# Multi-buffered context chunk loads in spare accumulator rows, with x-ahead, chunk-split and down-projection steps rescheduled

A Trainium2 kernel in raw Bass, reviewed for correctness before it was run.

## The reference

~~~python
import numpy as np
import jax
import jax.numpy as jnp
def _softmax(x, axis=-1):
    return jax.nn.softmax(x, axis=axis)
def _gelu(x):
    return jax.nn.gelu(x, approximate=True)
def _silu(x):
    return jax.nn.silu(x)
def _sigmoid(x):
    return jax.nn.sigmoid(x)
def _layernorm(x, axis=-1, eps=1e-05):
    m = jnp.mean(x, axis=axis, keepdims=True)
    v = jnp.var(x, axis=axis, keepdims=True)
    return (x - m) / jnp.sqrt(v + eps)
def _scatter_add(tgt, idx, src, axis=0):
    return tgt.at[idx].add(src)
def _segment_sum(src, seg, n):
    return jax.ops.segment_sum(src, seg, n)
kernel_name = 'mk_flamingo_gated_d1_seqx_r4_ab5aec'
def setup_inputs(seed: int=0):
    np.random.seed(seed)
    _w = jnp.asarray
    def _rec_inputs():
        import jax
        import jax.numpy as jnp
        _rk = jax.random.key(seed)
        x = -0.0003929 + 0.9999 * jax.random.normal(jax.random.fold_in(_rk, 1), (4, 512, 512), jnp.float32)
        _lenS = 512 - jax.random.randint(jax.random.fold_in(_rk, 7), (4,), 0, max(1, 512 // 4) + 1, jnp.int32)
        _lenS2 = 1024 - jax.random.randint(jax.random.fold_in(_rk, 8), (4,), 0, max(1, 1024 // 4) + 1, jnp.int32)
        _ctx_2048P = jax.random.normal(jax.random.fold_in(_rk, 11), (4, 16, 512), jnp.float32)
        _ctx_2048c = jax.random.dirichlet(jax.random.fold_in(_rk, 511), 0.3 * jnp.ones((16,), jnp.float32), (4, 1024))
        _ctx_2048t = jnp.einsum('bsk,bkd->bsd', _ctx_2048c, _ctx_2048P)
        _ctx_2048t = _ctx_2048t * jax.lax.rsqrt(jnp.mean(jnp.square(_ctx_2048t)) + 1e-12) * 0.953939
        ctx_2048 = -0.000514642 + 1.00011 * (_ctx_2048t + 0.3 * jax.random.normal(jax.random.fold_in(_rk, 611), (4, 1024, 512), jnp.float32))
        _g = jax.random.normal(jax.random.fold_in(_rk, 9001), (2, 1), jnp.float32)
        _g = jnp.sign(_g) * jnp.maximum(jnp.abs(_g), 1.0) + (_g == 0) * 1.0
        g_xattn = _g[0]
        g_ffn = _g[1]
        return (x, ctx_2048, g_xattn, g_ffn)
    x, ctx_2048, g_xattn, g_ffn = _rec_inputs()
    def _L0_xattn_setup():
        import jax, jax.numpy as jnp
        import numpy as np
        NUM_HEADS = 16
        def _qdq(x):
            s = jnp.maximum(jnp.max(jnp.abs(x), axis=-1, keepdims=True) / 127.0, 1e-08)
            return jnp.clip(jnp.round(x / s), -127.0, 127.0) * s
        key = jax.random.key(seed)
        ks = jax.random.split(key, 8)
        B, N, M, D = (2, 1024, 128, 512)
        w_std = 0.02
        return {'x': jax.random.normal(ks[0], (B, N, D), jnp.float32), 'cond': jax.random.normal(ks[1], (B, M, D), jnp.float32), 'wq': jax.random.normal(ks[2], (D, D), jnp.float32) * w_std, 'bq': jax.random.normal(ks[3], (D,), jnp.float32) * w_std, 'wkv': jax.random.normal(ks[4], (2 * D, D), jnp.float32) * w_std, 'bkv': jax.random.normal(ks[5], (2 * D,), jnp.float32) * w_std, 'wp': jax.random.normal(ks[6], (D, D), jnp.float32) * w_std, 'bp': jax.random.normal(ks[7], (D,), jnp.float32) * w_std}
    _L0_xattn_all = _L0_xattn_setup()
    _L0_xattn_in = {k: v for k, v in _L0_xattn_all.items() if k in ('wq', 'bq', 'wkv', 'bkv', 'wp', 'bp')}
    del _L0_xattn_all
    def _L0_ffn_setup():
        import jax, jax.numpy as jnp
        import numpy as np
        B, S, H, I = (1, 64, 512, 1536)
        def _quantized_matmul(x, w, scale):
            wq = w.astype(jnp.float8_e4m3fn).astype(x.dtype)
            y = jnp.einsum('bsi,io->bso', x, wq)
            return y * scale
        key = jax.random.key(seed)
        ks = jax.random.split(key, 7)
        return {'x': jax.random.normal(ks[0], (B, S, H), dtype=jnp.float32), 'gate_w': jax.random.normal(ks[1], (H, I), dtype=jnp.float32) * 0.02, 'up_w': jax.random.normal(ks[2], (H, I), dtype=jnp.float32) * 0.02, 'down_w': jax.random.normal(ks[3], (I, H), dtype=jnp.float32) * 0.02, 'gate_scale': jax.random.uniform(ks[4], (I,), dtype=jnp.float32, minval=0.5, maxval=1.5), 'up_scale': jax.random.uniform(ks[5], (I,), dtype=jnp.float32, minval=0.5, maxval=1.5), 'down_scale': jax.random.uniform(ks[6], (H,), dtype=jnp.float32, minval=0.5, maxval=1.5)}
    _L0_ffn_all = _L0_ffn_setup()
    _L0_ffn_in = {k: v for k, v in _L0_ffn_all.items() if k in ('gate_w', 'up_w', 'down_w', 'gate_scale', 'up_scale', 'down_scale')}
    del _L0_ffn_all
    return {'x': x, 'ctx_2048': ctx_2048, 'g_xattn': g_xattn, 'g_ffn': g_ffn, 'L0_xattn_wq': _L0_xattn_in['wq'], 'L0_xattn_bq': _L0_xattn_in['bq'], 'L0_xattn_wkv': _L0_xattn_in['wkv'], 'L0_xattn_bkv': _L0_xattn_in['bkv'], 'L0_xattn_wp': _L0_xattn_in['wp'], 'L0_xattn_bp': _L0_xattn_in['bp'], 'L0_ffn_gate_w': _L0_ffn_in['gate_w'], 'L0_ffn_up_w': _L0_ffn_in['up_w'], 'L0_ffn_down_w': _L0_ffn_in['down_w'], 'L0_ffn_gate_scale': _L0_ffn_in['gate_scale'], 'L0_ffn_up_scale': _L0_ffn_in['up_scale'], 'L0_ffn_down_scale': _L0_ffn_in['down_scale']}
def reference(x, ctx_2048, g_xattn, g_ffn, L0_xattn_wq, L0_xattn_bq, L0_xattn_wkv, L0_xattn_bkv, L0_xattn_wp, L0_xattn_bp, L0_ffn_gate_w, L0_ffn_up_w, L0_ffn_down_w, L0_ffn_gate_scale, L0_ffn_up_scale, L0_ffn_down_scale):
    import jax
    import jax.numpy as jnp
    def _L0_xattn_ref(x, cond, wq, bq, wkv, bkv, wp, bp):
        import jax, jax.numpy as jnp
        import numpy as np
        NUM_HEADS = 16
        def _qdq(x):
            s = jnp.maximum(jnp.max(jnp.abs(x), axis=-1, keepdims=True) / 127.0, 1e-08)
            return jnp.clip(jnp.round(x / s), -127.0, 127.0) * s
        B, N, C = x.shape
        M = cond.shape[1]
        H = NUM_HEADS
        Dh = C // H
        q = _qdq(x) @ _qdq(wq).T + bq
        kv = cond @ wkv.T + bkv
        k, v = jnp.split(kv, 2, axis=-1)
        q = q.reshape(B, N, H, Dh)
        k = k.reshape(B, M, H, Dh)
        v = v.reshape(B, M, H, Dh)
        scale = 1.0 / np.sqrt(Dh)
        attn = jax.nn.softmax(jnp.einsum('bnhd,bmhd->bhnm', q, k) * scale, axis=-1)
        o = jnp.einsum('bhnm,bmhd->bnhd', attn, v).reshape(B, N, C)
        out = _qdq(o) @ _qdq(wp).T + bp
        return out
    def _L0_ffn_ref(x, gate_w, up_w, down_w, gate_scale, up_scale, down_scale):
        import jax, jax.numpy as jnp
        import numpy as np
        B, S, H, I = (1, 64, 512, 1536)
        def _quantized_matmul(x, w, scale):
            wq = w.astype(jnp.float8_e4m3fn).astype(x.dtype)
            y = jnp.einsum('bsi,io->bso', x, wq)
            return y * scale
        gate = jax.nn.silu(_quantized_matmul(x, gate_w, gate_scale))
        up = _quantized_matmul(x, up_w, up_scale)
        fuse = gate * up
        return _quantized_matmul(fuse, down_w, down_scale)
    x = x + jnp.tanh(g_xattn[0]) * _L0_xattn_ref(_layernorm(x, axis=-1), ctx_2048, L0_xattn_wq, L0_xattn_bq, L0_xattn_wkv, L0_xattn_bkv, L0_xattn_wp, L0_xattn_bp)
    x = x + jnp.tanh(g_ffn[0]) * _L0_ffn_ref(_layernorm(x, axis=-1), L0_ffn_gate_w, L0_ffn_up_w, L0_ffn_down_w, L0_ffn_gate_scale, L0_ffn_up_scale, L0_ffn_down_scale)
    return x
_drawn_inputs = setup_inputs
def setup_inputs(seed=0):
    import zlib
    import numpy as np
    out = dict(_drawn_inputs(seed))
    spreads = {}
    factors = {'L0_xattn_wq': 8.0, 'L0_xattn_bq': 173.902, 'L0_xattn_bkv': 7.759, 'L0_xattn_bp': 3.729}
    for name, (base, spread) in spreads.items():
        noise = np.random.default_rng([zlib.crc32(name.encode()), seed]).standard_normal(out[name].shape)
        drawn = base * np.exp(spread * noise) if base else spread * noise
        out[name] = jnp.asarray(drawn.astype(out[name].dtype))
    for name, factor in factors.items():
        out[name] = (out[name] * factor).astype(out[name].dtype)
    return out
~~~

## The kernel before

This version passed the check below.

Parts that the change does not touch are left out, as marked.

~~~python
from contextlib import ExitStack
import numpy as np
import concourse.bass as bass
from concourse import mybir
ALU = mybir.AluOpType
ACT = mybir.ActivationFunctionType
AX = mybir.AxisListType
F32 = mybir.dt.float32
F16 = mybir.dt.float16
BF16 = mybir.dt.bfloat16
U16 = mybir.dt.uint16
P = 128
B, N, C = 4, 512, 512
M = 1024
H, DH = 16, 32
F = 1536
HG = P // DH
G = H // HG
CT, NT, MT, FT = C // P, N // P, M // P, F // P
SCALE = 1.0 / float(np.sqrt(DH))
EPS = 1e-5
ROUND = 1.5 * 2.0 ** 23
CMAX = 60000.0
FREE_RING, HEAD_RING = (0, 1, 2, 3), (0, 1, 2, 3, 4, 5)
O_BANK, DEN_BANK, QUAD, PAIR = 4, 5, 4, 6
PAIRS0 = (2, 6)
K_SEQ0 = [f"K{n}" for n in (0, 2, 4, 6, 1, 3, 5, 7)]
TURNED = ["SX"] + [f"XT{c}" for c in range(CT)]
EARLY_V = ["V0", "V1"]
A_SEQ0 = (K_SEQ0 + EARLY_V + TURNED + [f"Q{c}" for c in range(CT)]
          + [f"V{m}" for m in range(len(EARLY_V), MT)])
A_BANK = {n: HEAD_RING[k % 6] for k, n in enumerate(A_SEQ0[:-MT + len(EARLY_V)])}
A_BANK.update({f"V{m}": FREE_RING[m % 4] for m in range(len(EARLY_V), MT)})
HI_SEQ = [f"Q{c}" for c in range(CT)] + [f"K{n}" for n in range(8)]
HI_SEQ0 = [n for n in A_SEQ0 if n[0] in "QK"]
FFN_SEQ = [f"GU{i}" for i in range(2 * FT)] + [f"DOWN{t}" for t in range(NT)]
CHAIN_LAST = (["DEN"] + [f"O{t}" for t in range(NT)] + [f"OQT{c}" for c in range(CT)]
              + [f"PROJ{t}" for t in range(NT)] + [f"X2T{c}" for c in range(CT)])
CHAIN = (["V0"] + CHAIN_LAST[0:5] + ["V1", "V2", "V3"] + CHAIN_LAST[5:9] + ["V4"] + CHAIN_LAST[9:13]
         + ["V5", "V6", "V7"] + TURNED + CHAIN_LAST[13:])
WIDE = HI_SEQ + FFN_SEQ
D_SEQ, D_SEQ_LAST = CHAIN + WIDE, CHAIN_LAST + FFN_SEQ
D_BANK = {n: k % 8 for k, n in enumerate(CHAIN)}
D_BANK.update({n: FREE_RING[k % 4] for k, n in enumerate(WIDE)})
D_BANK_LAST = {n: k % 8 for k, n in enumerate(D_SEQ_LAST)}
def quads(g, a=0, b=2 * NT):
    return [("Q", g, i) for i in range(a, b)]
def pairs(g, a=0, b=4 * NT):
    return [("P", g, i) for i in range(a, b)]
STEPS0 = {"V2": quads(0, 0, 1), "V3": quads(0, 1, 2), "V4": quads(0, 2, 3), "V5": quads(0, 3, 4),
          "V6": quads(0, 4, 6), "V7": quads(0, 6, 8)}
LEAD0 = [("S", 0, 0)] + quads(1, 0, 2)
UNIT_LIST0 = (pairs(1, 4) + pairs(2, 0, 1) + [("S", 1, 0)] + pairs(2, 1) + pairs(3, 0, 1) + [("S", 2, 0)]
              + [("W", 0, 0)] + pairs(3, 1, 3) + [("W", 1, 0)] + pairs(3, 3) + [("S", 3, 0)])
_sizes = [2] * 7 + [3, 3] + [2] * 6 + [3, 3] + [2] * 15
UNIT_STEPS0 = {u: UNIT_LIST0[sum(_sizes[:u]):sum(_sizes[:u + 1])] for u in range(G * MT)}
K_STEPS = {f"K{n}": [s] for n, s in zip(range(2, 8), quads(0, 0, 6))}
GU_LIST = quads(0, 6, 8) + quads(1, 0, 1) + [("S", 0, 0)] + quads(1, 1) + quads(2, 0, 1)
GU_STEPS = {f"GU{2 * i}": [s] for i, s in enumerate(GU_LIST)}
DOWN_LIST = [("S", 1, 0)] + quads(2, 1)
DOWN_STEPS = {f"DOWN{t}": DOWN_LIST[2 * t:2 * t + 2] for t in range(NT)}
UNIT_STEPS = {u: [s] for u, s in enumerate([("S", 2, 0)] + pairs(3), 1)}
UNIT_STEPS[4 * NT + 3] = [("S", 3, 0)]
_units0 = [s for u in range(G * MT) for s in UNIT_STEPS0[u]]
assert _units0 == UNIT_LIST0
UNIT_LISTS = [UNIT_LIST0] + [[s for u in sorted(UNIT_STEPS) for s in UNIT_STEPS[u]]] * (B - 1)
AHEAD_UNITS = ((3, 5, 7, 18, 20) + tuple(range(22, 30)), (2, 3, 4) + tuple(range(9, 19)))
AHEAD = {**K_STEPS, **GU_STEPS, **DOWN_STEPS}
STREAM0 = [s for n in A_SEQ0 for s in STEPS0.get(n, [])] + LEAD0 + UNIT_LIST0
STREAM = [s for n in WIDE for s in AHEAD.get(n, [])] + [s for u in range(G * MT) for s in UNIT_STEPS.get(u, [])]
FULLS, FULL_AT, FREE_BEFORE, FREE_AFTER, PREVIOUS = 0, {}, {}, {}, {}
_frees, _before = 0, None
for _b in range(B):
    for _s in (STREAM0 if _b == 0 else STREAM):
        FULLS += _s[0] != "W"
        FULL_AT[_b, _s], FREE_BEFORE[_b, _s], PREVIOUS[_b, _s] = FULLS, _frees, _before
        _frees += {"Q": 2, "P": 1, "S": 0, "W": 0}[_s[0]]
        FREE_AFTER[_b, _s] = _frees
        _before = (_b, _s)
for _k, _s in enumerate(UNIT_LIST0):
    PREVIOUS[0, _s] = (0, UNIT_LIST0[_k - 2]) if _k >= 2 else (0, LEAD0[-1])
REDUCES = 4 * NT
assert _frees == B * G * REDUCES
UNITS = G * MT
P_SLOTS = 8
ADDED, ADDED_LAST = (0, 2, 4, 6), (0, 1, 2, 3, 4, 5)
POOL_ADDS = (G - 1) * len(ADDED) * HG
DVE_ADDS = len(ADDED_LAST) * HG
CTX_CHUNK = 128
CHUNKS = M // CTX_CHUNK
CHUNKS_BY_GATES = (3, 6, 9)
WCH = 512
W_STEPS = 3 * (C * F // P // WCH)
W_UNITS = (1,) * 18 + (1, 0, 1, 1, 1) + (1, 1, 1, 1, 1, 1, 1, 1, 0)
WP_UNITS, WP_ROWS = (9, 10, 11, 13), (12, 14)
W_VARIANCE, W_GATES = 10, sum(W_UNITS)
DOWN_FREE = 6
STACK_DMAS = 6 * HG + 1
X_COPIES = 1 + CT
DVE_LOW = CT + 2 * CT
DVE_WQ = DVE_LOW + 14
DVE_WP = DVE_WQ
DVE_SETUP = DVE_WP + 18
def a_count(name):
    return A_SEQ0.index(name) + 1
def a_free_count(name):
    return sum(n[0] not in "SX" for n in A_SEQ0[:A_SEQ0.index(name) + 1])
def hi_count(b, name):
    return b * len(HI_SEQ) + (HI_SEQ0 if b == 0 else HI_SEQ).index(name) + 1
def by_dve(name):
    return name[:2] not in ("OQ", "GU", "SX", "XT")
D_FREES = sum(map(by_dve, D_SEQ))
def d_seq(b):
    return D_SEQ_LAST if b == B - 1 else D_SEQ
def d_full_count(b, name):
    return b * len(D_SEQ) + d_seq(b).index(name) + 1
def d_free_count(b, name):
    seq = d_seq(b)
# ... lines 119 to 131 left out
def added(b, u):
    g, t = divmod(u, MT)
    return b > 0 and t in (ADDED if g < G - 1 else ADDED_LAST)
def pool_adds(b, u, j):
    g, t = divmod(u, MT)
    return (b - 1) * POOL_ADDS + (g * len(ADDED) + ADDED.index(t)) * HG + j + 1
def dve_adds(b, u, j):
    return (b - 1) * DVE_ADDS + ADDED_LAST.index(u % MT) * HG + j + 1
# ... lines 140 to 147 left out
class Steps:
    def __init__(self, eng, sem):
        self.eng, self.sem, self.n = eng, sem, 0
    def mark(self, ins):
        ins.then_inc(self.sem, 1)
        self.n += 1
        return self.n
    def wait(self, n):
        self.eng.wait_ge(self.sem, n)
def build(nc, ctxT, x, wq, wkvT, wp, gate_w, up_w, down_w, bqT, bkT, bv, bp, gsT, usT, ds,
          g_x, g_f, out):
    with ExitStack() as ctx:
        def sb(name, shape, dt=F32):
            return ctx.enter_context(nc.sbuf_tensor(name, shape, dt))
        def sem(name):
            return ctx.enter_context(nc.semaphore(name))
        ps = ctx.enter_context(nc.psum_tensor("ps", [P, 8, 512], F32))
# ... lines 165 to 192 left out
        table = sb("table", [P, 1])
        cf = sb("cf", [P, CT, CTX_CHUNK])
        acc = sb("acc", [P, HG, N])
        ctx_hi = sb("ctx_hi", [P, CT, M], F16)
        ctx_lo = sb("ctx_lo", [P, CT, M], F16)
        w_in = acc[:, 0:2, :]
        w_mag = acc[:, 2, :].bitcast(BF16).rearrange("p (s n) -> p s n", s=2)
        xres = sb("xres", [P, NT, C])
        vv = sb("vv", [P, MT, C])
        kst = sb("kst", [P, 2, HG, M], F16)
        qst = sb("qst", [P, 2, HG, N], F16)
        xs = sb("xs", [P, NT, C])
        xq = sb("xq", [P, NT, C], BF16)
        crow = sb("crow", [HG, 2, N], F16)
# ... lines 207 to 214 left out
        rden = sb("rden", [P, NT, H])
        diag = cf[:, :, :].rearrange("p c m -> p (c m)")
        k_reg = sb("k_reg", [P, 2, CT * M], F16)
        q_reg = sb("q_reg", [P, 2, CT * N], F16)
# ... lines 219 to 221 left out
        qlo = q_reg[:, 1, :].rearrange("p (c n) -> p c n", c=CT)
        x2T = xs[:, :, :].rearrange("p t n -> p (t n)").bitcast(F16).rearrange("p (s c n) -> p s c n", s=2, c=CT)
        tmp = qst[:, 1, :, :].rearrange("p j n -> p (j n)").bitcast(F32).rearrange("p (s n) -> p s n", s=2)
        fus = xq[:, :, :].rearrange("p t n -> p (t n)").bitcast(F32).rearrange("p (s n) -> p s n", s=2)
# ... lines 226 to 235 left out
        xqT = r1[:, 8:10, :].rearrange("p a n -> p (a n)").bitcast(BF16).rearrange("p (c n) -> p c n", c=CT)
        down = acc[:, 0:2, :]
        f2 = r1[:, :, :].rearrange("p a n -> p (a n)").bitcast(F16).rearrange(
            "p (s t n) -> p s t n", s=2, t=FT)
        wst = w_up[:, :, :].rearrange("p c f -> p (c f)").bitcast(F32)[:, 0:CT * C].rearrange("p (t c) -> p t c", t=CT)
        wrows = w_down[:, 0:CT, :].bitcast(BF16)
        wdiag = w_down[:, CT:CT + 2, :].rearrange("p a n -> p (a n)").bitcast(F32)
        wkst = vv[:, :, :].rearrange("p (c a) n -> p c (a n)", c=CT)
        cst = r1[:, 0:8, :].rearrange("p (c a) n -> p c (a n)", c=CT)
        biases_in, minus_in, wq_turned = sem("biases_in"), sem("minus_in"), sem("wq_turned")
        consts_in, wq_in, wp_in, wk_in, wv_in = (
            sem("consts_in"), sem("wq_in"), sem("wp_in"), sem("wk_in"), sem("wv_in"))
        c0_in = [sem("c0_in0"), sem("c0_in1")]
        rows_ready, wv_low, xr_ready, x_copied = (
            sem("rows_ready"), sem("wv_low"), sem("xr_ready"), sem("x_copied"))
        pool_setup, dve_setup, act_setup, pe_setup, split_hi, pre_step = (
            sem("pool_setup"), sem("dve_setup"), sem("act_setup"), sem("pe_setup"), sem("split_hi"), sem("pre_step"))
        w_loaded = [sem("w_loaded0"), sem("w_loaded1")]
        rows_set = sem("rows_set")
        w_mask, w_magnitude, w_done, w_step = sem("w_mask"), sem("w_magnitude"), sem("w_done"), sem("w_step")
        ctx_in, ctx_hi_done, ctx_ready = sem("ctx_in"), sem("ctx_hi_done"), sem("ctx_ready")
        xs_in, xn_ready, x_in, x_biased, stored, x_done = (
            sem("xs_in"), sem("xn_ready"), sem("x_in"), sem("x_biased"), sem("stored"), sem("x_done"))
        a_full, a_free, a_hi, qt_ready = sem("a_full"), sem("a_free"), sem("a_hi"), sem("qt_ready")
        dve_step, var_ready, rstd_ready = sem("dve_step"), sem("var_ready"), sem("rstd_ready")
        xq_ready, diag_ready, oy_ready, oq_ready, oqt_copied, x2_ready = (
            sem("xq_ready"), sem("diag_ready"), sem("oy_ready"), sem("oq_ready"), sem("oqt_copied"), sem("x2_ready"))
        stack_in = [sem("stack_in0"), sem("stack_in1")]
        m_full, m_free, cm_ready, crow_ready = sem("m_full"), sem("m_free"), sem("cm_ready"), sem("crow_ready")
        s_full, exp_done, p_used = sem("s_full"), sem("exp_done"), sem("p_used")
        p_pool, p_dve, acc_read = sem("p_pool"), sem("p_dve"), sem("acc_read")
        o_full, o_out, den_out = sem("o_full"), sem("o_out"), sem("den_out")
        d_full, d_free, x2_hi, silu_done, fu_ready, f_hi, f_ready = (
            sem("d_full"), sem("d_free"), sem("x2_hi"), sem("silu_done"), sem("fu_ready"),
            sem("f_hi"), sem("f_ready"))
        def bank(n, rows=P, dt=F32):
            v = ps[0:rows, n, :]
            return v if dt == F32 else v.bitcast(dt)
        w_steps, w_at = [], {}
        def gate_steps(name, src, dst):
            rows = src.rearrange("(c p) f -> p c f", p=P)
            for c in range(CT):
                for k in range(F // WCH):
                    w_at[name, c, k] = len(w_steps)
                    w_steps.append((rows[:, c, k * WCH:(k + 1) * WCH], dst[:, c, k * WCH:(k + 1) * WCH]))
        def down_steps(tiles):
            rows = down_w.rearrange("(c p) f -> p c f", p=P)
            for c in tiles:
                w_at["down", c] = len(w_steps)
                w_steps.append((rows[:, c, :], w_down[:, c, :]))
        gate_steps("gate", gate_w, w_gate)
        down_steps(range(DOWN_FREE, FT))
        gate_steps("up", up_w, w_up)
        down_steps(range(DOWN_FREE))
        assert len(w_steps) == W_STEPS
        block = ctx.enter_context(nc.Block())
        @block.sync
        def _(sp):
# ... lines 294 to 297 left out
            for half in range(2):
                cols = slice(half * 512, (half + 1) * 512)
                sp.dma_start(cst[:, :, cols], ctxT[0].rearrange("(c p) m -> p c m", p=P)[:, :, cols]
                             ).then_inc(c0_in[half], 16)
            sp.dma_start(xs[:, :, :], x[0].rearrange("(t p) c -> p t c", p=P)).then_inc(xs_in, 16)
            sp.dma_start(wst, wq.rearrange("(t p) c -> p t c", p=P)).then_inc(wq_in, 16)
            sp.dma_start(wkst[:, :, C:2 * C], wkv_rows[:, :, C:2 * C]).then_inc(wv_in, 16)
# ... lines 305 to 322 left out
            def load_x(b):
                sp.dma_start(xs[:, :, :], x[b].rearrange("(t p) c -> p t c", p=P)).then_inc(xs_in, 16)
            def load_residual(b):
                sp.dma_start(xres[:, :, :], x[b].rearrange("(t p) c -> p t c", p=P)).then_inc(x_in, 16)
# ... lines 327 to 336 left out
            for b in range(B):
# ... lines 338 to 342 left out
                if b < B - 1:
# ... lines 344 to 349 left out
                    shift_row(b + 1, 0)
                    sp.wait_ge(fu_ready, (b + 1) * FT)
                    stack(qst, (qhi, qlo, qhi), 1)
                    if b + 2 < B:
                        sp.wait_ge(d_full, d_full_count(b, f"GU{2 * FT - 1}"))
                        load_x(b + 2)
                    shift_row(b + 1, 1)
                rows = out[b].rearrange("(t p) c -> p t c", p=P)
                for t in range(NT):
                    sp.wait_ge(x_done, b * NT + t + 1)
                    sp.dma_start(rows[:, t, :], xres[:, t, :]).then_inc(stored, 16)
                if b < B - 1:
                    sp.wait_ge(stored, (b + 1) * NT * 16)
                    load_residual(b + 1)
            sp.wait_ge(stored, B * NT * 16)
        @block.gpsimd
        def _(pool):
            nc.gpsimd.memset(identf[:, :], 0.0).then_inc(pool_setup, 1)
            nc.gpsimd.memset(esel[:, :, :], 0.0).then_inc(pool_setup, 1)
            nc.gpsimd.memset(zero[:, :], 0.0).then_inc(pool_setup, 1)
            pool.wait_ge(pool_setup, 1)
            nc.gpsimd.affine_select(out=identf[:, :], in_=identf[:, :], compare_op=ALU.not_equal, fill=1.0,
                                    base=0, pattern=[[-1, P]], channel_multiplier=1).then_inc(pool_setup, 1)
            nc.gpsimd.memset(onesf[:, :], 1.0).then_inc(pool_setup, 1)
            nc.gpsimd.memset(mhalf[:, :], -0.5).then_inc(pool_setup, 1)
            pool.wait_ge(pool_setup, 4)
            nc.gpsimd.tensor_copy(identb[:, :], identf[:, :]).then_inc(pool_setup, 1)
            def load_ctx(b, c):
                pool.dma_start(cf[:, :, :], ctxT[b].rearrange("(c p) m -> p c m", p=P)[
                    :, :, c * CTX_CHUNK:(c + 1) * CTX_CHUNK]).then_inc(ctx_in, 16)
            def split_ctx(b, c):
                n = (b - 1) * CHUNKS + c + 1
                pool.wait_ge(ctx_in, n * 16)
                cols = slice(c * CTX_CHUNK, (c + 1) * CTX_CHUNK)
                nc.gpsimd.tensor_tensor(ctx_hi[:, :, cols], cf[:, :, :],
                                        zero[:, 0:1].unsqueeze(2).broadcast_to([P, CT, CTX_CHUNK]),
                                        ALU.add).then_inc(ctx_hi_done, 1)
                pool.wait_ge(ctx_hi_done, n)
                nc.gpsimd.tensor_tensor(ctx_lo[:, :, cols], cf[:, :, :], ctx_hi[:, :, cols],
                                        ALU.subtract).then_inc(ctx_ready, 1)
                pool.wait_ge(ctx_ready, n)
            def inverse_deviation(n):
                pool.wait_ge(var_ready, n)
                nc.gpsimd.tensor_tensor(rstd[:, :], mv[:, :, 1], mhalf[:, :], ALU.pow).then_inc(rstd_ready, 1)
            def w_load(k):
                pool.dma_start(w_in[:, k % 2, :], w_steps[k][0]).then_inc(w_loaded[k % 2], 16)
            nc.gpsimd.memset(minus[:, :], -1.0).then_inc(rows_set, 1)
            pool.wait_ge(pool_setup, 7)
            for g in range(G):
                nc.gpsimd.memset(esel[:, g, g:g + 1], 1.0).then_inc(rows_set, 1)
            def round_weights(k):
                pool.wait_ge(w_magnitude, k + 1)
                nc.gpsimd.tensor_tensor(w_in[:, k % 2, :], w_in[:, k % 2, :], w_mag[:, k % 2, :],
                                        ALU.add).then_inc(w_step, 1)
                pool.wait_ge(w_step, k + 1)
                nc.gpsimd.tensor_tensor(w_steps[k][1], w_in[:, k % 2, :], w_mag[:, k % 2, :],
                                        ALU.subtract).then_inc(w_done, 1)
                if k + 2 < W_STEPS:
                    pool.wait_ge(w_done, k + 1)
                    w_load(k + 2)
            inverse_deviation(1)
            w_load(0)
            w_load(1)
            pool.wait_ge(xn_ready, NT)
            for c in range(CT):
                pool.wait_ge(split_hi, 3 * CT + c + 1)
                nc.gpsimd.tensor_tensor(wkv_lo[:, c, C:2 * C], wkst[:, c, C:2 * C], wkv_hi[:, c, C:2 * C],
                                        ALU.subtract).then_inc(wv_low, 1)
            def residual_bias(b):
                pool.wait_ge(x_in, (b + 1) * 16)
                for t in range(NT):
                    nc.gpsimd.tensor_tensor(xres[:, t, :], xres[:, t, :], bp_bc[:, :], ALU.add).then_inc(x_biased, 1)
            def chunk(b, c):
                split_ctx(b, c)
                if c + 1 < CHUNKS:
                    load_ctx(b, c + 1)
            def first_units():
                pool.wait_ge(act_setup, 2)
                pool.wait_ge(a_full, a_count(f"V{MT - 1}"))
                load_ctx(1, 0)
                done = 0
                for k in range(W_STEPS):
                    if k == w_at["up", 0, 0]:
                        pool.wait_ge(pe_setup, 3)
                        residual_bias(0)
                    if k == W_GATES:
                        for c in range(done, CHUNKS):
                            chunk(1, c)
                        return
                    round_weights(k)
                    if k == W_VARIANCE:
                        inverse_deviation(variance_of_x(1))
                    if k % 2 and done < CHUNKS:
                        chunk(1, done)
                        done += 1
            def add_units(b):
                for u in range((G - 1) * MT):
# ... lines 447 to 449 left out
                    if u == 0:
                        pool.wait_ge(x_done, b * NT)
                    elif t == ADDED[0]:
                        pool.wait_ge(acc_read, (b - 1) * (G - 1) + g)
                    for j in range(HG):
                        i = u * HG + j
                        pool.wait_ge(exp_done, pair_count(b, u, j))
                        if t != ADDED[0]:
                            pool.wait_ge(p_pool, pool_adds(b, u, j) - HG)
                        other = zero[:, 0:1].broadcast_to([P, N]) if t == ADDED[0] else acc[:, j, :]
                        nc.gpsimd.tensor_tensor(acc[:, j, :], prob[:, i % P_SLOTS, :], other,
                                                ALU.add).then_inc(p_pool, 1)
                    if u == ADDED[2] and b < B - 1:
                        inverse_deviation(variance_of_x(b + 1))
                residual_bias(b)
            for b in range(B):
                if b == 0:
                    first_units()
                else:
                    add_units(b)
                inverse_deviation(variance_of_x2(b))
                ahead = b + 2 < B
                if ahead:
                    pool.wait_ge(d_full, d_full_count(b, "K7"))
                    load_ctx(b + 2, 0)
                for i in range(FT):
                    if b == 0 and W_GATES + i < W_STEPS:
                        round_weights(W_GATES + i)
                    pool.wait_ge(f_hi, b * FT + i + 1)
                    nc.gpsimd.tensor_tensor(f2[:, 1, i, :], fus[:, i % 2, :], f2[:, 0, i, :],
                                            ALU.subtract).then_inc(f_ready, 1)
                    if ahead and i in CHUNKS_BY_GATES:
                        chunk(b + 2, CHUNKS_BY_GATES.index(i))
                for c in range(len(CHUNKS_BY_GATES), CHUNKS if ahead else 0):
                    chunk(b + 2, c)
        @block.scalar
        def _(act):
            act.wait_ge(wk_in, 16)
            for c in range(CT):
                nc.scalar.copy(wkv_hi[:, c, 0:C], wkst[:, c, 0:C]).then_inc(split_hi, 1)
# ... lines 490 to 528 left out
            for t in range(NT):
                act.wait_ge(xr_ready, t + 1)
                nc.scalar.activation(xq[:, t, :], xs[:, t, :], ACT.Copy, bias=-ROUND).then_inc(xq_ready, 1)
            first_k_halves(K_SEQ0[6:8])
            x_turned(a_full, a_count, lambda name: A_BANK[name])
# ... lines 534 to 554 left out
            for b in range(B):
# ... lines 556 to 579 left out
                if b < B - 1:
                    for t in range(NT):
                        act.wait_ge(xr_ready, (b + 1) * NT + t + 1)
                        nc.scalar.activation(xq[:, t, :], xs[:, t, :], ACT.Copy, bias=-ROUND).then_inc(xq_ready, 1)
                    act.wait_ge(ctx_ready, (b + 1) * CHUNKS)
                    for t in range(NT):
                        nc.scalar.activation(diag[:, t * P:(t + 1) * P], identf[:, :], ACT.Copy,
# ... lines 587 to 603 left out
                def f_split(i):
                    if i == 0 and b < B - 1:
                        act.wait_ge(d_free, d_free_count(b, f"Q{CT - 1}"))
                    act.wait_ge(fu_ready, b * FT + i + 1)
                    nc.scalar.copy(f2[:, 0, i, :], fus[:, i % 2, :]).then_inc(f_hi, 1)
                for i in range(FT):
                    name = f"GU{2 * i}"
                    act.wait_ge(d_full, d_full_count(b, name))
                    if i >= 2:
                        act.wait_ge(fu_ready, b * FT + i - 1)
                    nc.scalar.activation(tmp[:, i % 2, :], bank(d_bank(b, name)), ACT.Silu,
                                         scale=gs_c[:, i:i + 1]).then_inc(silu_done, 1)
                    if i >= 1:
                        f_split(i - 1)
                f_split(FT - 1)
        @block.vector
        def _(dve):
            step = Steps(dve, dve_step)
            setup = [0]
            def chain(ins, wait=True):
                ins.then_inc(dve_setup, 1)
                setup[0] += 1
                if wait:
                    dve.wait_ge(dve_setup, setup[0])
            def quantise_weight(dst_scale):
# ... lines 629 to 635 left out
                for t in tiles:
# ... lines 637 to 639 left out
                    if t % 2:
                        yield
            def scales(src, sx, halves=(range(NT),)):
                for part in halves:
                    for t in part:
                        n = step.mark(nc.vector.tensor_reduce(am[:, t:t + 1], src[:, t, :], AX.X, ALU.max,
                                                              apply_absolute_value=True))
# ... lines 647 to 650 left out
                step.wait(step.mark(nc.vector.reciprocal(rs[:, :], sx[:, :])))
            def scaled(src, tiles):
                return [step.mark(nc.vector.tensor_scalar(src[:, t, :], src[:, t, :], rs[:, t:t + 1], 127.0,
                                                          ALU.mult, ALU.min)) for t in tiles]
            def raised(src, tiles, after):
                for t, n in zip(tiles, after):
                    step.wait(n)
                    yield nc.vector.tensor_scalar(src[:, t, :], src[:, t, :], -127.0, ROUND, ALU.max, ALU.add)
            def moments(src, halves=(range(NT),), after=None):
                for part in halves:
                    for t in part:
                        if after:
                            step.wait(after[t])
# ... lines 664 to 667 left out
                for t in range(NT):
                    m = step.mark(nc.vector.bn_aggr(mv[:, t, :], st6[:, t, :]))
                step.wait(m)
                nc.vector.tensor_scalar(mv[:, :, 1], mv[:, :, 1], EPS, None, ALU.add).then_inc(var_ready, 1)
            def normalised(dst, src, tiles=range(NT)):
                return [nc.vector.tensor_scalar(dst[:, t, :], src[:, t, :], mv[:, t, 0:1], rstd[:, t:t + 1],
                                                ALU.subtract, ALU.mult) for t in tiles]
            def whole(parts):
                for _ in parts:
                    pass
            def scale_diagonals():
                for t in range(NT):
                    nc.vector.tensor_scalar(diag[:, t * P:(t + 1) * P], identf[:, :], sx_in[:, t:t + 1], None,
                                            ALU.mult).then_inc(diag_ready, 1)
            def x_ahead(n):
                halves = (range(0, 2), range(2, NT))
                dve.wait_ge(xs_in, (n + 1) * 16)
                yield from moments(xs, halves)
                yield
                dve.wait_ge(rstd_ready, variance_of_x(n))
                for part in halves:
                    for ins in normalised(xs, xs, part):
                        ins.then_inc(xn_ready, 1)
                    yield
                dve.wait_ge(xn_ready, (n + 1) * NT)
                yield from scales(xs, sx_in, halves)
                for part in halves:
                    ends = scaled(xs, part)
                    yield
                    for ins in raised(xs, part, ends):
                        ins.then_inc(xr_ready, 1)
                    yield
            def k_low(b, n, bank_no, free):
                ct, half = divmod(n, 2)
                cols = slice(half * 512, (half + 1) * 512)
                dve.wait_ge(a_hi, hi_count(b, f"K{n}"))
                nc.vector.scalar_tensor_tensor(out=klo[:, ct, cols], in0=bank(bank_no),
                                               scalar=bk_c[:, ct:ct + 1], in1=khi[:, ct, cols],
                                               op0=ALU.add, op1=ALU.subtract).then_inc(free, 1)
            def q_scaled(n, src):
                nc.vector.scalar_tensor_tensor(
                    out=qt[:, n % 2, :], in0=src, scalar=sw_q[:, n:n + 1], in1=sx_bc,
                    op0=ALU.mult, op1=ALU.mult).then_inc(qt_ready, 1)
            def q_low(b, n, free):
                dve.wait_ge(a_hi, hi_count(b, f"Q{n}"))
                nc.vector.scalar_tensor_tensor(out=qlo[:, n, :], in0=qt[:, n % 2, :], scalar=bq_c[:, n:n + 1],
# ... lines 714 to 750 left out
            dve.wait_ge(xs_in, 16)
            whole(moments(xs))
            dve.wait_ge(wq_in, 16)
            whole(quantise_weight(sw_q))
# ... lines 755 to 759 left out
            dve.wait_ge(rstd_ready, 1)
            for ins in normalised(xs, xs):
                ins.then_inc(xn_ready, 1)
            first_lows(K_SEQ0[:2])
            dve.wait_ge(xn_ready, NT)
            whole(scales(xs, sx_in))
            first_lows(K_SEQ0[2:4])
            for ins in raised(xs, range(NT), scaled(xs, range(NT))):
                ins.then_inc(xr_ready, 1)
            dve.wait_ge(pool_setup, 7)
            first_lows(K_SEQ0[4:5])
# ... lines 771 to 814 left out
            for b in range(B):
                last = b == B - 1
                ahead = x_ahead(b + 1) if not last else None
                for u in range(UNITS):
# ... lines 819 to 824 left out
                    if g == G - 1 and added(b, u):
                        if t == ADDED_LAST[0]:
                            dve.wait_ge(acc_read, b * (G - 1))
                        for j in range(HG):
                            i = u * HG + j
                            dve.wait_ge(exp_done, pair_count(b, u, j))
                            if t == ADDED_LAST[0]:
                                nc.vector.tensor_copy(acc[:, j, :], prob[:, i % P_SLOTS, :]).then_inc(p_dve, 1)
                            else:
                                dve.wait_ge(p_dve, dve_adds(b, u, j) - HG)
# ... lines 835 to 861 left out
                for ins in raised(onrm, range(NT), scaled(onrm, range(NT))):
                    ins.then_inc(oy_ready, 1)
                next_v(1, 2, 3)
                dve.wait_ge(x_biased, b * NT + NT)
# ... lines 866 to 881 left out
                for ins in normalised(x2, xres):
                    ins.then_inc(x2_ready, 1)
                next_v(7)
                for c in range(CT):
# ... lines 886 to 902 left out
                for i in range(FT):
# ... lines 904 to 908 left out
                    dve.wait_ge(d_full, d_full_count(b, name))
                    dve.wait_ge(silu_done, b * FT + i + 1)
                    if i >= 2:
                        dve.wait_ge(f_ready, b * FT + i - 1)
                    nc.vector.scalar_tensor_tensor(out=fus[:, i % 2, :], in0=bank(d_bank(b, name)),
                                                   scalar=us_c[:, i:i + 1], in1=tmp[:, i % 2, :],
# ... lines 915 to 929 left out
        def _(pe):
# ... lines 931 to 1063 left out
            def totals(b, g):
                if g < G - 1:
                    pe.wait_ge(p_pool, (b - 1) * POOL_ADDS + (g + 1) * len(ADDED) * HG)
                else:
                    pe.wait_ge(p_dve, b * DVE_ADDS)
# ... lines 1069 to 1116 left out
            for b in range(B):
# ... lines 1118 to 1142 left out
                for name in d_seq(b):
                    out_bank = d_bank(b, name)
                    out = bank(out_bank)
                    kind = name.rstrip("0123456789") if name[:3] != "X2T" else "X2T"
                    n = int(name[len(kind):] or 0)
                    ahead = [lambda s=s: maxima(b + 1, s) for s in AHEAD.get(name, [])] if not last else []
                    before = d_before(b, name)
                    if before is None:
                        pass
                    elif before[:2] == "GU":
                        pe.wait_ge(fu_ready, b * FT + int(before[2:]) // 2 + 1)
                    elif before[:3] == "OQT":
                        pe.wait_ge(oqt_copied, b * CT + int(before[3:]) + 1)
# ... lines 1156 to 1159 left out
                    if kind == "V":
                        if n == 0:
                            pe.wait_ge(ctx_ready, (b + 1) * CHUNKS)
                        v_product(out, n, d_full)
                    elif kind == "DEN":
# ... lines 1165 to 1192 left out
                        q_product(out, n, d_full)
                    elif kind == "K":
                        k_product(out, n, d_full, ahead)
                    elif kind == "GU":
                        i, k = divmod(n, 2)
                        if n == 0:
                            pe.wait_ge(d_free, d_free_count(b, f"X2T{CT - 1}"))
                        if b == 0 and i % (WCH // P) == 0:
                            pe.wait_ge(w_done, w_at[("gate", "up")[k], CT - 1, i // (WCH // P)] + 1)
                        pair(out, [((w_gate, w_up)[k][:, c, i * P:(i + 1) * P], x2T[:, s, c, :])
                                   for c in range(CT) for s in range(2)], d_full)
                        for step in ahead:
                            step()
                    else:
                        for i in range(FT):
                            if ahead and i and i % (FT // 3) == 0:
                                ahead.pop(0)()
                            if n == 0:
                                if b == 0:
                                    pe.wait_ge(w_done, w_at["down", i] + 1)
                                pe.wait_ge(f_ready, b * FT + i + 1)
                            for s in range(2):
                                mm = nc.tensor.matmul(out, f2[:, s, i, n * P:(n + 1) * P], w_down[:, i, :],
                                                      start=(i == 0 and s == 0), stop=(i == FT - 1 and s == 1))
                        mm.then_inc(d_full, 1)
def kernel(**inputs):
    import concourse.bacc as bacc
    from concourse.bass_utils import run_bass_kernel_spmd
    a = {k: np.asarray(v) for k, v in inputs.items()}
    cols = lambda v: v.reshape(-1, P).T
    laid = {
        "ctxT": a["ctx_2048"].transpose(0, 2, 1),
        "x": a["x"],
        "wq": a["L0_xattn_wq"],
# ... lines 1227 to 1243 left out
    for name, v in laid.items():
        v = np.ascontiguousarray(v)
        arrays[f"in_{name}"] = v
        args[name] = nc.dram_tensor(f"in_{name}", v.shape, mybir.dt.from_np(v.dtype), kind="ExternalInput").ap()
    out = nc.dram_tensor("out", (B, N, C), F32, kind="ExternalOutput").ap()
# ... lines 1249 to 1252 left out
~~~

## The change

The context for a later batch used to pass through one staging buffer, `cf`, so each chunk's load waited for the previous split. The change adds staging space in `acc[:, 2:4, :]`: two buffers for batch 1 and three for later batches, with three rotating load semaphores. With loads running ahead, all eight splits fit between the FFN gate steps. The normalisation and quantisation of the next x are cut into single-tile steps spread over more attention units, and the interleaved maxima inside DOWN move to steps 2 and 8.

~~~diff
--- before.py
+++ after.py
@@ -56,16 +56,17 @@
 UNIT_STEPS0 = {u: UNIT_LIST0[sum(_sizes[:u]):sum(_sizes[:u + 1])] for u in range(G * MT)}
 K_STEPS = {f"K{n}": [s] for n, s in zip(range(2, 8), quads(0, 0, 6))}
 GU_LIST = quads(0, 6, 8) + quads(1, 0, 1) + [("S", 0, 0)] + quads(1, 1) + quads(2, 0, 1)
 GU_STEPS = {f"GU{2 * i}": [s] for i, s in enumerate(GU_LIST)}
+DOWN_BESIDE = (2, 8)
 DOWN_LIST = [("S", 1, 0)] + quads(2, 1)
 DOWN_STEPS = {f"DOWN{t}": DOWN_LIST[2 * t:2 * t + 2] for t in range(NT)}
 UNIT_STEPS = {u: [s] for u, s in enumerate([("S", 2, 0)] + pairs(3), 1)}
 UNIT_STEPS[4 * NT + 3] = [("S", 3, 0)]
 _units0 = [s for u in range(G * MT) for s in UNIT_STEPS0[u]]
 assert _units0 == UNIT_LIST0
 UNIT_LISTS = [UNIT_LIST0] + [[s for u in sorted(UNIT_STEPS) for s in UNIT_STEPS[u]]] * (B - 1)
-AHEAD_UNITS = ((3, 5, 7, 18, 20) + tuple(range(22, 30)), (2, 3, 4) + tuple(range(9, 19)))
+AHEAD_UNITS = (tuple(range(4, 9)) + tuple(range(14, 31)), tuple(range(1, 6)) + tuple(range(8, 25)))
 AHEAD = {**K_STEPS, **GU_STEPS, **DOWN_STEPS}
 STREAM0 = [s for n in A_SEQ0 for s in STEPS0.get(n, [])] + LEAD0 + UNIT_LIST0
 STREAM = [s for n in WIDE for s in AHEAD.get(n, [])] + [s for u in range(G * MT) for s in UNIT_STEPS.get(u, [])]
 FULLS, FULL_AT, FREE_BEFORE, FREE_AFTER, PREVIOUS = 0, {}, {}, {}, {}
@@ -87,9 +88,9 @@
 POOL_ADDS = (G - 1) * len(ADDED) * HG
 DVE_ADDS = len(ADDED_LAST) * HG
 CTX_CHUNK = 128
 CHUNKS = M // CTX_CHUNK
-CHUNKS_BY_GATES = (3, 6, 9)
+CHUNKS_BY_GATES = (1, 2, 4, 5, 7, 8, 10, 11)
 WCH = 512
 W_STEPS = 3 * (C * F // P // WCH)
 W_UNITS = (1,) * 18 + (1, 0, 1, 1, 1) + (1, 1, 1, 1, 1, 1, 1, 1, 0)
 WP_UNITS, WP_ROWS = (9, 10, 11, 13), (12, 14)
@@ -252,9 +253,10 @@
             sem("pool_setup"), sem("dve_setup"), sem("act_setup"), sem("pe_setup"), sem("split_hi"), sem("pre_step"))
         w_loaded = [sem("w_loaded0"), sem("w_loaded1")]
         rows_set = sem("rows_set")
         w_mask, w_magnitude, w_done, w_step = sem("w_mask"), sem("w_magnitude"), sem("w_done"), sem("w_step")
-        ctx_in, ctx_hi_done, ctx_ready = sem("ctx_in"), sem("ctx_hi_done"), sem("ctx_ready")
+        ctx_in = [sem("ctx_in0"), sem("ctx_in1"), sem("ctx_in2")]
+        ctx_hi_done, ctx_ready = sem("ctx_hi_done"), sem("ctx_ready")
         xs_in, xn_ready, x_in, x_biased, stored, x_done = (
             sem("xs_in"), sem("xn_ready"), sem("x_in"), sem("x_biased"), sem("stored"), sem("x_done"))
         a_full, a_free, a_hi, qt_ready = sem("a_full"), sem("a_free"), sem("a_hi"), sem("qt_ready")
         dve_step, var_ready, rstd_ready = sem("dve_step"), sem("var_ready"), sem("rstd_ready")
@@ -373,14 +375,18 @@
             nc.gpsimd.memset(onesf[:, :], 1.0).then_inc(pool_setup, 1)
             nc.gpsimd.memset(mhalf[:, :], -0.5).then_inc(pool_setup, 1)
             pool.wait_ge(pool_setup, 4)
             nc.gpsimd.tensor_copy(identb[:, :], identf[:, :]).then_inc(pool_setup, 1)
+            def chunk_buffer(b, c):
+                rows = acc[:, 2:4, :].rearrange("p a (c m) -> p a c m", c=CT)
+                return ((cf, rows[:, 1]) if b == 1 else (cf, rows[:, 0], rows[:, 1]))[c % (2 if b == 1 else 3)]
             def load_ctx(b, c):
-                pool.dma_start(cf[:, :, :], ctxT[b].rearrange("(c p) m -> p c m", p=P)[
-                    :, :, c * CTX_CHUNK:(c + 1) * CTX_CHUNK]).then_inc(ctx_in, 16)
+                pool.dma_start(chunk_buffer(b, c)[:, :, :], ctxT[b].rearrange("(c p) m -> p c m", p=P)[
+                    :, :, c * CTX_CHUNK:(c + 1) * CTX_CHUNK]).then_inc(ctx_in[c % 3], 16)
             def split_ctx(b, c):
                 n = (b - 1) * CHUNKS + c + 1
-                pool.wait_ge(ctx_in, n * 16)
+                pool.wait_ge(ctx_in[c % 3], ((b - 1) * len(range(c % 3, CHUNKS, 3)) + c // 3 + 1) * 16)
+                cf = chunk_buffer(b, c)
                 cols = slice(c * CTX_CHUNK, (c + 1) * CTX_CHUNK)
                 nc.gpsimd.tensor_tensor(ctx_hi[:, :, cols], cf[:, :, :],
                                         zero[:, 0:1].unsqueeze(2).broadcast_to([P, CT, CTX_CHUNK]),
                                         ALU.add).then_inc(ctx_hi_done, 1)
@@ -419,15 +425,17 @@
                 pool.wait_ge(x_in, (b + 1) * 16)
                 for t in range(NT):
                     nc.gpsimd.tensor_tensor(xres[:, t, :], xres[:, t, :], bp_bc[:, :], ALU.add).then_inc(x_biased, 1)
             def chunk(b, c):
+                buffers = 2 if b == 1 else 3
                 split_ctx(b, c)
-                if c + 1 < CHUNKS:
-                    load_ctx(b, c + 1)
+                if c + buffers < CHUNKS:
+                    load_ctx(b, c + buffers)
             def first_units():
                 pool.wait_ge(act_setup, 2)
                 pool.wait_ge(a_full, a_count(f"V{MT - 1}"))
-                load_ctx(1, 0)
+                for c in range(2):
+                    load_ctx(1, c)
                 done = 0
                 for k in range(W_STEPS):
                     if k == w_at["up", 0, 0]:
                         pool.wait_ge(pe_setup, 3)
@@ -470,9 +478,10 @@
                 inverse_deviation(variance_of_x2(b))
                 ahead = b + 2 < B
                 if ahead:
                     pool.wait_ge(d_full, d_full_count(b, "K7"))
-                    load_ctx(b + 2, 0)
+                    for c in range(3):
+                        load_ctx(b + 2, c)
                 for i in range(FT):
                     if b == 0 and W_GATES + i < W_STEPS:
                         round_weights(W_GATES + i)
                     pool.wait_ge(f_hi, b * FT + i + 1)
@@ -679,9 +688,9 @@
                 for t in range(NT):
                     nc.vector.tensor_scalar(diag[:, t * P:(t + 1) * P], identf[:, :], sx_in[:, t:t + 1], None,
                                             ALU.mult).then_inc(diag_ready, 1)
             def x_ahead(n):
-                halves = (range(0, 2), range(2, NT))
+                halves = [range(t, t + 1) for t in range(NT)]
                 dve.wait_ge(xs_in, (n + 1) * 16)
                 yield from moments(xs, halves)
                 yield
                 dve.wait_ge(rstd_ready, variance_of_x(n))
@@ -690,13 +699,14 @@
                         ins.then_inc(xn_ready, 1)
                     yield
                 dve.wait_ge(xn_ready, (n + 1) * NT)
                 yield from scales(xs, sx_in, halves)
+                ends = []
                 for part in halves:
-                    ends = scaled(xs, part)
+                    ends += scaled(xs, part)
                     yield
-                    for ins in raised(xs, part, ends):
-                        ins.then_inc(xr_ready, 1)
+                for ins in raised(xs, range(NT), ends):
+                    ins.then_inc(xr_ready, 1)
                     yield
             def k_low(b, n, bank_no, free):
                 ct, half = divmod(n, 2)
                 cols = slice(half * 512, (half + 1) * 512)
@@ -1204,9 +1214,9 @@
                         for step in ahead:
                             step()
                     else:
                         for i in range(FT):
-                            if ahead and i and i % (FT // 3) == 0:
+                            if ahead and i in DOWN_BESIDE:
                                 ahead.pop(0)()
                             if n == 0:
                                 if b == 0:
                                     pe.wait_ge(w_done, w_at["down", i] + 1)
~~~

## The check

The check is the build for the chip, then a run in the instruction-level simulator with its race detector on. The run must end, and the outputs must be finite and agree with the reference within bounds. The ways it can end:

A. it passes
B. a data race: two accesses to the same memory (SBUF, PSUM or DRAM) that nothing orders, a PSUM bank conflict among them
C. a semaphore race: a wait that different increments can meet, or an increment or clear that is not ordered with a wait and can change what the wait sees
D. deadlock or hang: instructions wait on each other for ever, whether the build finds the cycle, the simulator stops, or the run times out
E. NaN or inf turns up in an output or on the way
F. wrong values: finite, but they differ from the reference by more than the check allows
G. a read of memory that was never written or still holds another tile's data, or an access out of bounds
H. the build refuses the kernel: no space, an operand or instruction that the hardware rules do not allow, or a check of the builder such as low-precision accumulation
I. the chip stops the program with an error

## The review, before the run

**Staging buffers in `acc` (highest risk).** `chunk_buffer` gives batch 1 `cf` and `acc[:, 3]`, and every later batch `cf`, `acc[:, 2]` and `acc[:, 3]`. During weight rounding `acc` already has other owners: `w_in = acc[:, 0:2, :]` and `w_mag = acc[:, 2, :].bitcast(BF16)...`. The two bf16 slots of `w_mag` fill all 2048 bytes of `acc[:, 2]` in each partition. Batch 1 avoids that row. What matters is whether rounding is over when batch 2 starts loading.

- `W_STEPS` = 3 · (512·1536/128/512) = 36.
- `W_GATES` = sum(`W_UNITS`) = 18 + 4 + 8 = 30.
- `first_units` returns at `k == W_GATES`. Steps 30 to 35 (down tiles 0 to 5) run in batch 0's FFN loop: `if b == 0 and W_GATES + i < W_STEPS: round_weights(W_GATES + i)`, for i = 0..5.
- At b = 0, `ahead = b + 2 < B` holds. Before that loop, Pool waits only for `d_full` of K7 and issues `load_ctx(2, 0..2)`. Chunk 1 goes to `rows[:, 0]`, which is `acc[:, 2]`.

The DMA of chunk 1 therefore writes `acc[:, 2]` while `round_weights(30)` and its successors read `w_mag[:, k % 2, :]`. Pool first waits on `ctx_in[1]` in `split_ctx(2, 1)`, at i = 2, after `round_weights(30..32)`. The wait for K7 orders nothing about `w_mag`. By the Trainium skill's "DMA: Bandwidth & Descriptors", only the full completion count says that the data has landed, so Pool's program order does not order its own reads against the DMA.

The producer of `w_mag` collides too. `w_load(32)` is issued inside `round_weights(30)`, so magnitude 32 can only be written after the chunk load was issued. The signals visible for that producer are the weight loads and Pool's rounding progress; none is `ctx_in`.

Chunk 4 (4 % 3 = 1) repeats the conflict. It is loaded into `acc[:, 2]` at the end of `chunk(2, 1)` at i = 2 and split only at i = 7, while steps 33 to 35 still write and read `w_mag`. Without a detector, the down weights would be rounded with context bytes and batch 2's context would contain magnitudes.

**Other buffers.**
- `acc[:, 3]` for batch 1 is outside `w_in` and `w_mag`; no visible user conflicts with it.
- `down = acc[:, 0:2, :]` is disjoint from rows 2 and 3.
- For batch 3, loaded in b = 1, rounding is finished. PE's matmuls on `acc` precede K7 in order. Pool finishes its splits before the next `add_units`.
- `cf` against `diag`: the load still waits for K7, as before.

**Semaphores.** Residues 0, 1 and 2 hold 3, 3 and 2 chunks per batch, matching `len(range(c % 3, CHUNKS, 3))`. Batch 1 keeps c and c+1 in flight on different semaphores. Later batches issue c+3 only after split c has waited for `ctx_ready`. No semaphore has two loads in flight.

**Chunk count.** `CHUNKS_BY_GATES` has eight entries, so the trailing loop is empty and every chunk is split once.

**x-ahead.** Assuming one yield per part in the hidden lines of `moments` and `scales`, there are 4 + 1 + 4 + 4 + 4 + 4 = 21 yields, and 22 units are listed. The first five reach `var_ready`, at unit 8 (b = 0) or 5 (later). Pool's inverse deviation comes after step 10 or unit 4, and DVE waits for it at unit 14 or 8. No cycle appears. `raised` waits for each tile's own mark in `ends`.

**DOWN.** `DOWN_BESIDE` pops two steps per tile, as `FT // 3` did, in the same order.

**Shapes.** `rows[:, 1]` is `[P, 4, 128]` fp32, equal to `cf`. The local `cf` in `split_ctx` does not shadow the one in `chunk_buffer`.

Least trust: `chunk_buffer`'s test `b == 1`, because batch 2 is also loaded before rounding ends.

A 4%, B 87%, C 1%, D 2%, E 1%, F 4%, G 0.5%, H 0.4%, I 0.1%.

Forecast: B

## The result

The version failed with a data race.

~~~text
RaceCondition: Single-core race (core 0)
WRITE(acc) without proper synchronization with prior op WRITE(acc) that updates ctx_in1 to 64, but this WRITE only waited on ctx_in1 >= 48. The prior op is SDMA packets on SWDGE queue 0 (qPoolDynamic) engines 0,1,2,3,4,5,6,7,8,9,10,11,12,13,14,15 (#41 on engine 0).
Prior Instruction I-831 :  PL DMACopy out=[dt.float32@acc_set+1024:[[2048, 128], [128, 4], [1, 128]]] in=[dt.float32@in_ctxT_set+1048704:[[1024, 128], [131072, 4], [1, 128]]] queue=qPoolDynamic mode=Copy oob_is_err=True cce_op=AluOpType.bypass single_packet=False ant_dge_precooked=False  update:S[ctx_in1]+=16
Current Instruction I-3485 : DVE TensorScalarPtr wait:S[w_done]>=29 out=[dt.uint16@acc_set+2048:[[4096, 128], [1, 512]]] in=[dt.uint16@acc_set+1:[[4096, 128], [2, 512]], 32640] op0=AluOpType.bitwise_and reverse0=False op1=AluOpType.bypass reverse1=False apply_transpose=False is_tensor_scalar_addr=False is_scalar_tensor_tensor=False is_tensor_tensor_scan=False negate_second_output=False  update:S[w_mask]++1
~~~

## The repair

A later version passed the same check. Against the failing version:

~~~diff
--- before.py
+++ after.py
@@ -372,19 +372,19 @@
             pool.wait_ge(pool_setup, 1)
             nc.gpsimd.affine_select(out=identf[:, :], in_=identf[:, :], compare_op=ALU.not_equal, fill=1.0,
                                     base=0, pattern=[[-1, P]], channel_multiplier=1).then_inc(pool_setup, 1)
             nc.gpsimd.memset(onesf[:, :], 1.0).then_inc(pool_setup, 1)
             nc.gpsimd.memset(mhalf[:, :], -0.5).then_inc(pool_setup, 1)
             pool.wait_ge(pool_setup, 4)
             nc.gpsimd.tensor_copy(identb[:, :], identf[:, :]).then_inc(pool_setup, 1)
             def chunk_buffer(b, c):
                 rows = acc[:, 2:4, :].rearrange("p a (c m) -> p a c m", c=CT)
-                return ((cf, rows[:, 1]) if b == 1 else (cf, rows[:, 0], rows[:, 1]))[c % (2 if b == 1 else 3)]
+                return ((cf, rows[:, 1]) if b < 3 else (cf, rows[:, 0], rows[:, 1]))[c % (2 if b < 3 else 3)]
             def load_ctx(b, c):
                 pool.dma_start(chunk_buffer(b, c)[:, :, :], ctxT[b].rearrange("(c p) m -> p c m", p=P)[
                     :, :, c * CTX_CHUNK:(c + 1) * CTX_CHUNK]).then_inc(ctx_in[c % 3], 16)
             def split_ctx(b, c):
                 n = (b - 1) * CHUNKS + c + 1
                 pool.wait_ge(ctx_in[c % 3], ((b - 1) * len(range(c % 3, CHUNKS, 3)) + c // 3 + 1) * 16)
                 cf = chunk_buffer(b, c)
                 cols = slice(c * CTX_CHUNK, (c + 1) * CTX_CHUNK)
                 nc.gpsimd.tensor_tensor(ctx_hi[:, :, cols], cf[:, :, :],
@@ -420,19 +420,19 @@
             for c in range(CT):
                 pool.wait_ge(split_hi, 3 * CT + c + 1)
                 nc.gpsimd.tensor_tensor(wkv_lo[:, c, C:2 * C], wkst[:, c, C:2 * C], wkv_hi[:, c, C:2 * C],
                                         ALU.subtract).then_inc(wv_low, 1)
             def residual_bias(b):
                 pool.wait_ge(x_in, (b + 1) * 16)
                 for t in range(NT):
                     nc.gpsimd.tensor_tensor(xres[:, t, :], xres[:, t, :], bp_bc[:, :], ALU.add).then_inc(x_biased, 1)
             def chunk(b, c):
-                buffers = 2 if b == 1 else 3
+                buffers = 2 if b < 3 else 3
                 split_ctx(b, c)
                 if c + buffers < CHUNKS:
                     load_ctx(b, c + buffers)
             def first_units():
                 pool.wait_ge(act_setup, 2)
                 pool.wait_ge(a_full, a_count(f"V{MT - 1}"))
                 for c in range(2):
                     load_ctx(1, c)
                 done = 0
@@ -473,19 +473,19 @@
             for b in range(B):
                 if b == 0:
                     first_units()
                 else:
                     add_units(b)
                 inverse_deviation(variance_of_x2(b))
                 ahead = b + 2 < B
                 if ahead:
                     pool.wait_ge(d_full, d_full_count(b, "K7"))
-                    for c in range(3):
+                    for c in range(2 if b == 0 else 3):
                         load_ctx(b + 2, c)
                 for i in range(FT):
                     if b == 0 and W_GATES + i < W_STEPS:
                         round_weights(W_GATES + i)
                     pool.wait_ge(f_hi, b * FT + i + 1)
                     nc.gpsimd.tensor_tensor(f2[:, 1, i, :], fus[:, i % 2, :], f2[:, 0, i, :],
                                             ALU.subtract).then_inc(f_ready, 1)
                     if ahead and i in CHUNKS_BY_GATES:
                         chunk(b + 2, CHUNKS_BY_GATES.index(i))
~~~

## Which parts matter

Each of these was run through the same check:

- only the part of the repair at lines 381 to 381 (from `return ((cf, rows[:, 1]) if b == 1 else (cf, rows[:, 0], rows[:, 1]))[`) of the failing version: failed with a data race ("RaceCondition: Single-core race (core 0) / WRITE(cf) without proper synchronization with prior op WRITE(cf) that updates ctx_in0 to 64, but this WRITE only waited on ctx_in0 >= 48. Both are SDMA packets (numbered per (queue, engine) ring, over the whole run, in the order their producers registered them): prior is packets on SWDGE queue 0 (qPoolDynamic) engines 0,1,2,3,4,5,6,7,8,9,10,11,12,13,14,15 (#40 on engine 0); current is packets on SWDGE queue 0 (qPoolDynamic) engines 0,1,2,3,4,5,6,7,8,9,10,11,12,13,14,15 (#42 on engine 0): same ring (engine 0), bu")
- only the part of the repair at lines 429 to 429 (from `buffers = 2 if b == 1 else 3`) of the failing version: failed with a data race, as before
- only the part of the repair at lines 482 to 482 (from `for c in range(3):`) of the failing version: failed with a data race, as before
- the repair without its part at lines 381 to 381 (from `return ((cf, rows[:, 1]) if b == 1 else (cf, rows[:, 0], rows[:, 1]))[`) of the failing version: failed with a data race, as before
- the repair without its part at lines 429 to 429 (from `buffers = 2 if b == 1 else 3`) of the failing version: failed with a data race, as before
- the repair without its part at lines 482 to 482 (from `for c in range(3):`) of the failing version: failed with a data race ("RaceCondition: Single-core race (core 0) / WRITE(cf) without proper synchronization with prior op WRITE(cf) that updates ctx_in0 to 64, but this WRITE only waited on ctx_in0 >= 48. Both are SDMA packets (numbered per (queue, engine) ring, over the whole run, in the order their producers registered them): prior is packets on SWDGE queue 0 (qPoolDynamic) engines 0,1,2,3,4,5,6,7,8,9,10,11,12,13,14,15 (#40 on engine 0); current is packets on SWDGE queue 0 (qPoolDynamic) engines 0,1,2,3,4,5,6,7,8,9,10,11,12,13,14,15 (#42 on engine 0): same ring (engine 0), bu")

## Why

**The fault.** `chunk_buffer` gives batch 2 three staging buffers, and its index 1 is `rows[:, 0]`, which is `acc[:, 2]`. That row already has an owner: `w_mag = acc[:, 2, :].bitcast(BF16)...`, whose two bf16 slots fill it. The test `b == 1` assumes that weight rounding is over after batch 1's loads. In fact `W_GATES` is 30 of 36 steps, and steps 30 to 35 run in batch 0's gate loop, after `for c in range(3): load_ctx(b + 2, c)`.

**The message, decoded.**
- The prior write goes to `acc_set+1024`. A partition of `acc` holds 2048 fp32, so 1024 is the start of row 2.
- Its source offset is 1048704 = 2 · 524288 + 128, which is batch 2, chunk 1.
- Batch 1 puts chunks 1, 4 and 7 on `ctx_in1`, raising it to 48. Batch 2's chunk 1 raises it to 64.
- The current write is a Vector mask at `acc_set+2048` in uint16, which is row 2 again: slot 0 of `w_mag`, so an even step.
- It waits for `w_done` >= 29, met by `round_weights(28)`. Pool had already split batch 1's chunk 7 at k = 15, where it waited for `ctx_in1` >= 48. That is how the mask write comes to know 48 and not 64.

A wait for 29 fits the mask of step 30, since slot 0 is free once step 28 is rounded. The Vector lines are left out above, so the step number is an inference. Nothing orders this write against the DMA.

**The repair.** Only the new test in `chunk_buffer`, `b < 3`, takes the load off `w_mag`: batch 2 now alternates between `cf` and `acc[:, 3]`. The other two edits make the number of loads match two buffers. The runs of parts agree that all three are needed:
- With line 381 alone, three loads are still issued first. Chunks 0 and 2 both go to `cf`, and the tool reports WRITE(cf) with `ctx_in0` at 64 against 48. Leaving out only line 482 gives the same message.
- With line 429 alone, with line 482 alone, or without line 381, chunk 1 still goes to `acc[:, 2]`. Each run failed with a data race.
- Without line 429, chunk 1 is in `acc[:, 3]`, yet `chunk(2, 0)` loads chunk 3 there too before chunk 1 is split. This run also failed with a race. Its text is given only as "as before", so which pair was reported is not shown. By the code, chunk 2 would also never be loaded.

This cures the fault and does not merely silence the check: the two uses no longer share bytes. Batch 3 keeps three buffers, because its loads start in trip b = 1, after rounding has ended, and the repaired version passes with them.

**Unrelated.** The three `ctx_in` semaphores and their wait counts, `CHUNKS_BY_GATES`, `AHEAD_UNITS`, `DOWN_BESIDE` and the single-tile `x_ahead` steps all stay in the passing version.

The evidence does not settle what values the failing version would have produced, or whether later conflicts on the row, such as chunk 4 against steps 33 to 35, would have been reported.

## On a chip

Yes, harm is likely: the DMA and the Vector engine write the same bytes unordered, so context data can replace rounding magnitudes or magnitudes can replace batch 2's context. By the code, the magnitude of step 32 is written after the load of chunk 1 was issued and before Pool splits it. This rests on the code and on the Trainium skill's "Trainium Architecture — The Big Picture", which calls unsynchronised access to shared memory a real hazard; no chip run is shown.

## The review in hindsight

The review was right in letter and in cause. The deciding step was counting `W_GATES` as 30 against `W_STEPS` as 36 and concluding that "Steps 30 to 35 (down tiles 0 to 5) run in batch 0's FFN loop". With `chunk_buffer` laid over `w_mag`, this put the load of batch 2's chunk 1 into `acc[:, 2]` while rounding was unfinished.

It also placed the first Pool wait for that load correctly, at i = 2, and named the producer of `w_mag` as a second party. The tool reported that producer, a Vector write, and not the Pool read that the review put first. The pair appears to be step 30, one even step earlier than the magnitude 32 that the review proved to come after the issue of the load; both belong to the same conflict.

One sentence is firmer than its support: "the down weights would be rounded with context bytes and batch 2's context would contain magnitudes". Whether the down weights are damaged depends on when the DMA lands, and no run shows it.

## What to carry to other kernels

When a change borrows rows of a buffer for staging, list every alias of those rows and find the last trip in which each alias is still used, counting the steps that spill into a later loop, and the wait that orders the first load after that use. A branch on the batch number is only as good as that count. When the number of buffers changes, check the buffer choice, the first loads and the reload distance together: here each of them, left behind alone, still raced.
